# A change to a kernel

A Trainium2 kernel in raw Bass. Each change is traced through the code before it is run; then its result is given, and at the end why.

## The inputs

From the reference program:

~~~python
kernel_name = 'mk_dlrm_tower_d1_rec_r8_702ea5'
~~~

The reference program's inputs, by name, type and shape:

~~~text
r_dense_x: float32 [2048, 128]
ids: int32 [2048, 26]
tbl_0: float32 [1250, 128]
tbl_1: float32 [12500, 128]
tbl_2: float32 [1250, 128]
tbl_3: float32 [125000, 128]
tbl_4: float32 [1250, 128]
tbl_5: float32 [1250, 128]
tbl_6: float32 [1000, 128]
tbl_7: float32 [1000, 128]
tbl_8: float32 [12500, 128]
tbl_9: float32 [1000, 128]
tbl_10: float32 [1000, 128]
tbl_11: float32 [1000, 128]
tbl_12: float32 [1000, 128]
tbl_13: float32 [1250, 128]
tbl_14: float32 [12500, 128]
tbl_15: float32 [1000, 128]
tbl_16: float32 [1000, 128]
tbl_17: float32 [12500, 128]
tbl_18: float32 [12500, 128]
tbl_19: float32 [1000, 128]
tbl_20: float32 [12500, 128]
tbl_21: float32 [1250, 128]
tbl_22: float32 [1000, 128]
tbl_23: float32 [1250, 128]
tbl_24: float32 [1250, 128]
tbl_25: float32 [12500, 128]
W_top1: float32 [479, 512]
b_top1: float32 [512]
W_top2: float32 [512, 256]
b_top2: float32 [256]
W_top3: float32 [256, 1]
~~~

## The kernel

This version passes the check below.

~~~python
from contextlib import ExitStack
import concourse.bass as bass
from concourse import mybir
F32 = mybir.dt.float32
F32R = mybir.dt.float32r
I32 = mybir.dt.int32
ALU = mybir.AluOpType
ACT = mybir.ActivationFunctionType
B, D, F = 2048, 128, 26
NF = F + 1
H1, H2 = 512, 256
P = 128
SLOT = 32
TILE = P
PAIR = 2 * TILE
STEPS = B // PAIR
S4 = P // SLOT
GROUPS = TILE // S4
JB = 7
JS = S4 * JB
GW = 256
SETG = 4
SETS = GROUPS // SETG
N1, N2 = H1 // P, H2 // P
OH_FIELDS = (6, 7, 9, 10, 11, 12)
OH_ROWS = 1000
KT = 8
OH_P = OH_ROWS // KT
KH = KT // 2
NOH = len(OH_FIELDS)
ITEMS = [list(range(i, min(NOH, i + 2))) for i in range(0, NOH, 2)]
NI = len(ITEMS)
FILLS = [(i, k, 4 // len(tb)) for i, tb in enumerate(ITEMS) for k in range(0, KT, 4 // len(tb))]
NFILL = len(FILLS)
BUFS = 3
EARLY = NI - 1
EARLY_T = ITEMS[EARLY - 1][-1] + 1
AHEAD = 8
GATHERED = tuple(f for f in range(F) if f not in OH_FIELDS)
NG = len(GATHERED)
XS = NG
OS = NG + 1
SLOT_OF = GATHERED + (F,) + OH_FIELDS
QF = 4
QUAD_SLOTS = [range(XS, XS + 1)] + [range(v, v + QF) for v in range(0, NG, QF)]
QUADS = len(QUAD_SLOTS)
assert NG % QF == 0 and QUADS % 2 == 0 and NFILL % BUFS == 0 and NFILL == 12 and AHEAD == SETS
LATE = [("quad", 0), ("quad", 1), ("fill", 8), ("quad", 2), ("fill", 9), ("fill", 10), ("quad", 3), ("fill", 11),
        ("quad", 4), ("quad", 5)]
ALL_FILLS = [("fill", h) for h in range(AHEAD)]
LAST_PARTS = 12
L1_PARTS = SETS - 1
def tower_kernel(nc, x, ids, ids_oh, gathered, oh_tables, w1_pairs, w1_dense, w2, w3, b1, b2, out):
    ctx = ExitStack()
    with ctx:
        sb = lambda name, shape, dt=F32: ctx.enter_context(nc.sbuf_tensor(name, shape, dt))
        ps = lambda name, shape: ctx.enter_context(nc.psum_tensor(name, shape, F32))
        sem = lambda name: ctx.enter_context(nc.semaphore(name))
        ident = sb("ident", [P, P])
        first_row_i = sb("first_row_i", [P, 1], I32)
        first_row = sb("first_row", [P, 1])
        tab = sb("tab", [P, NOH, 2, KT, D], F32R)
        w1_sb = sb("w1_sb", [P, 2, JB + 1, H1], F32R)
        w2_sb = sb("w2_sb", [P, 2, N1, H2], F32R)
        w3_sb = sb("w3_sb", [P, N2])
        b1_sb = sb("b1_sb", [P, N1])
        b2_sb = sb("b2_sb", [P, N2])
        idx = [sb(f"idx{u}", [P, F], I32) for u in range(2)]
        rows = [sb(f"rows{u}", [P, NG + 1, D]) for u in range(2)]
        ids_b = sb("ids_b", [P, NOH, PAIR])
        onehot = [sb(f"onehot{r}", [P, 4 * PAIR], F32R) for r in range(BUFS)]
        emb = sb("emb", [P, GROUPS, 2, S4, SLOT], F32R)
        held = [sb("held0", [P, EARLY_T, TILE]),
                sb("held1", [P, NOH, TILE])]
        x_held = sb("x_held", [P, 2, S4, GROUPS], F32R)
        xz = sb("xz", [P, 2, 2, S4, GROUPS], F32R)
        gram = [sb(f"gram{u}", [P, JS, GROUPS]) for u in range(2)]
        zh = sb("zh", [P, 2, S4, JB, GROUPS], F32R)
        zl = sb("zl", [P, 2, S4, JB, GROUPS], F32R)
        h1 = sb("h1", [P, N1, PAIR])
        h1h = sb("h1h", [P, N1, PAIR], F32R)
        h1l = sb("h1l", [P, N1, PAIR], F32R)
        stage = sb("stage", [P, 512])
        h2 = h1[:, 0:N2, :]
        y_sb = sb("y_sb", [P, 2 * STEPS])
        y_rows = sb("y_rows", [2 * STEPS, TILE])
        turn = [nc.dram_tensor(f"turn{u}", (S4, SLOT, S4, JB * GROUPS), F32).ap() for u in range(2)]
        ps_t = [ps(f"ps_t{i}", [P, QF, TILE]) for i in range(2)]
        ps_g = [ps(f"ps_g{i}", [P, SETG, GW]) for i in range(2)]
        ps_m = [ps(f"ps_m{i}", [P, 2, PAIR]) for i in range(2)]
        consts_made = sem("consts_made")
        small_in = sem("small_in")
        chunk_in = [sem(f"chunk_in{r}") for r in range(10)]
        chunk_h = sem("chunk_h")
        chunk_l = sem("chunk_l")
        pads_zeroed = sem("pads_zeroed")
        room_seen = sem("room_seen")
        idx_in = [sem(f"idx_in{u}") for u in range(2)]
        ids_in = sem("ids_in")
        ids_less = sem("ids_less")
        x_in = [sem(f"x_in{u}") for u in range(2)]
        rows_in = [[sem(f"rows_in{u}_{k}") for k in range(QUADS)] for u in range(2)]
        onehot_made = sem("onehot_made")
        onehot_used = sem("onehot_used")
        item_out = sem("item_out")
        item_l = sem("item_l")
        held_h = sem("held_h")
        held_l = sem("held_l")
        quad_transposed = sem("quad_transposed")
        quad_h = sem("quad_h")
        quad_l = sem("quad_l")
        x_kept = sem("x_kept")
        set_done = sem("set_done")
        set_h = sem("set_h")
        set_moved = sem("set_moved")
        gram_out = [sem(f"gram_out{u}") for u in range(2)]
        z_in = [sem(f"z_in{u}") for u in range(2)]
        z_h = sem("z_h")
        z_l = sem("z_l")
        w1_done = sem("w1_done")
        h1_h = sem("h1_h")
        h1_l = sem("h1_l")
        w2_done = sem("w2_done")
        h2_made = sem("h2_made")
        w3_done = sem("w3_done")
        y_made = sem("y_made")
        y_turned = sem("y_turned")
        z_put = sem("z_put")
        last_zh = sem("last_zh")
        last_zl = sem("last_zl")
        rows_done = sem("rows_done")
        rows_made = sem("rows_made")
        rows_turned = sem("rows_turned")
        last_h1 = sem("last_h1")
        last_h1h = sem("last_h1h")
        last_h1l = sem("last_h1l")
        y_out = sem("y_out")
        block = ctx.enter_context(nc.Block())
        f32 = lambda ap: ap.bitcast(F32)
        x_t = x.rearrange("(t p) d -> t p d", p=TILE)
        ids_t = ids.rearrange("(t p) f -> t p f", p=TILE)
        ROWS_IN = 16 * QF
        fills_to = [max(h for h, f in enumerate(FILLS) if f[0] == i) + 1 for i in range(NI)]
        ends_item = {n - 1: i for i, n in enumerate(fills_to)}
        chunks = []
        for n in range(NOH):
            rows_of = oh_tables[n].rearrange("(p k) d -> p k d", k=KT)
            for a in range(2):
                ks = slice(KH * a, KH * (a + 1))
                chunks.append((rows_of[:, ks, :], OH_P, tab[0:OH_P, n, 0, ks, :], tab[0:OH_P, n, 1, ks, :]))
        TAB_CHUNKS = len(chunks)
        for jj in range(JB + 1):
            src = w1_pairs[:, jj, :] if jj < JB else w1_dense
            chunks.append((src, P, w1_sb[:, 0, jj, :], w1_sb[:, 1, jj, :]))
        for a in range(2):
            cs = slice(a * N1 // 2, (a + 1) * N1 // 2)
            chunks.append((w2[:, cs, :], P, w2_sb[:, 0, cs, :], w2_sb[:, 1, cs, :]))
        STAGES = [h1[:, 2 * x:2 * x + 2, :].rearrange("p a b -> p (a b)") for x in range(2)] + [stage[:]]
        NW = len(STAGES)
        STAGES += [g[:].rearrange("p j g -> p (j g)")[:, 0:512] for g in gram]
        STAGES += [rows[1][:, 4 * x:4 * x + 4, :].rearrange("p v d -> p (v d)") for x in range(NG // 4)]
        NS = len(STAGES)
        def stage_of(c):
            return c % NS if c < TAB_CHUNKS else (c - TAB_CHUNKS) % NW
        def chunks_in(c):
            before = [b for b in range(c) if stage_of(b) == stage_of(c)]
            return len(before) + 1, before[-1] + 1 if before else 0
        def staged(c):
            _, parts, hi, _ = chunks[c]
            at = STAGES[stage_of(c)][0:parts, :]
            return at if len(hi.shape) == 2 else at.rearrange("p (a b) -> p a b", a=hi.shape[1])
        def tables_beside(h):
            return range(2 * len(ITEMS[0]) * (h + 2) // 2, min(TAB_CHUNKS, 2 * len(ITEMS[0]) * (h + 3) // 2))
        def weights_beside(c):
            n = len(chunks) - TAB_CHUNKS
            return range(TAB_CHUNKS + n * c // SETS, TAB_CHUNKS + n * (c + 1) // SETS)
        LAST = STEPS - 1
        z_last = [onehot[part][:, 0:JB * TILE].rearrange("p (j b) -> p j b", b=TILE) for part in range(2)]
        z_value = gram[0][:].rearrange("p j g -> p (j g)").rearrange("p (j s g) -> p j s g", j=JB, s=S4)
        MOVES = [(s, q) for s in range(S4) for q in range(S4)]
        ACT_MOVES, POOL_MOVES = 6, 4
        def put_z(engine_copy, s, q):
            engine_copy(z_value[SLOT * q:SLOT * (q + 1), :, s, :],
                        gram[1][SLOT * s:SLOT * (s + 1), JB * q:JB * (q + 1), :]).then_inc(z_put, 1)
        def last_z(u):
            return z_value if u else f32(zl[:, 0]).rearrange("p s j g -> p j s g")
        def by_vector(part, a, b):
            return emb[:, :, part, :, a:b].rearrange("p g s f -> p f g s")
        def grouped(ap):
            return ap.rearrange("p f (g s) -> p f g s", s=S4)
        def columns(h):
            _, _, kb = FILLS[h]
            return onehot[h % BUFS][0:OH_P, :].rearrange("p (k n b) -> p k n b", k=kb, b=PAIR)
        @block.gpsimd
        def _(pool):
            nc.gpsimd.memset(ident[:], 0.0).then_inc(consts_made, 1)
            pool.wait_ge(consts_made, 1)
            nc.gpsimd.affine_select(out=ident[:], in_=ident[:], compare_op=ALU.not_equal, fill=1.0, base=0,
                                    pattern=[[-1, P]], channel_multiplier=1).then_inc(consts_made, 1)
            nc.gpsimd.iota(first_row_i[:], pattern=[[1, 1]], base=0, channel_multiplier=-KT).then_inc(consts_made, 1)
            def gather(t, first):
                for u in range(2):
                    pool.wait_ge(idx_in[u], 16 * t + 16)
                    if first and u == 1:
                        pool.wait_ge(chunk_l, TAB_CHUNKS)
                        pool.sem_inc(room_seen, 1)
                    for k in range(1, QUADS):
                        if not first:
                            pool.wait_ge(quad_transposed, 2 * QUADS * t - 2 * QUADS + QUADS * u + k + 1)
                            pool.sem_inc(room_seen, 1)
                        for v in QUAD_SLOTS[k]:
                            f = GATHERED[v]
                            pool.indirect_dma_start(
                                out=rows[u][:, v, :], out_offset=None, in_=gathered[v],
                                in_offset=bass.IndirectOffsetOnAxis(ap=idx[u][:, f:f + 1], axis=0),
                            ).then_inc(rows_in[u][k], 16)
            gather(0, True)
            with pool.Fori(1, STEPS) as t:
                gather(t, False)
            pool.wait_ge(set_moved, 2 * SETS * STEPS)
            pool.wait_ge(gram_out[0], 16 * S4 * STEPS)
            for s, q in MOVES[ACT_MOVES:ACT_MOVES + POOL_MOVES]:
                put_z(nc.gpsimd.tensor_copy, s, q)
        @block.sync
        def _(sp):
            def load_idx(t, u, first):
                if not first:
                    sp.wait_ge(rows_in[u][QUADS - 1], ROWS_IN * t)
                sp.dma_start(idx[u][:], ids_t[2 * t + u]).then_inc(idx_in[u], 16)
            def load_x(t, u, first):
                if not first:
                    sp.wait_ge(quad_transposed, 2 * QUADS * t - 2 * QUADS + QUADS * u + 1)
                sp.dma_start(rows[u][:, XS, :], x_t[2 * t + u]).then_inc(x_in[u], 16)
            def load_ids(t, first):
                if not first:
                    sp.wait_ge(onehot_made, NFILL * t)
                sp.dma_start(ids_b[:].bitcast(I32), ids_oh[:, bass.ts(t, PAIR)].partition_broadcast(P)
                             ).then_inc(ids_in, 16)
            def spread(t, u):
                sp.wait_ge(set_moved, 2 * SETS * t + SETS * (u + 1))
                for s in range(S4):
                    sp.dma_start(turn[u][:, :, s, :].rearrange("q i c -> i q c"),
                                 gram[u][SLOT * s:SLOT * (s + 1), :, :].rearrange("i (q j) g -> i q (j g)", q=S4)
                                 ).then_inc(gram_out[u], 16)
            def gather_z(t, u, first):
                if not first and u == 0:
                    sp.wait_ge(w1_done, 2 * t)
                sp.wait_ge(gram_out[u], 16 * S4 * t + 16 * S4)
                sp.dma_start(f32(zl[:, u]).rearrange("p s j g -> p (s j g)"),
                             turn[u].rearrange("q i s c -> (q i) (s c)")).then_inc(z_in[u], 16)
            def step(t, first, last):
                if not last:
                    load_idx(t + 1, 0, False)
                if not first:
                    spread(t - 1, 1)
                    gather_z(t - 1, 1, False)
                if not last:
                    load_x(t + 1, 0, False)
                    load_ids(t + 1, False)
                if first:
                    for c in range(TAB_CHUNKS, len(chunks)):
                        load_chunk(c)
                if not last:
                    load_idx(t + 1, 1, False)
                spread(t, 0)
                gather_z(t, 0, first)
                if not last:
                    load_x(t + 1, 1, False)
            def load_chunk(c):
                n, before = chunks_in(c)
                if before:
                    sp.wait_ge(chunk_l, before)
                sp.dma_start(staged(c), chunks[c][0]).then_inc(chunk_in[stage_of(c)], 16)
            load_idx(0, 0, True)
            load_chunk(0)
            load_ids(0, True)
            for c in range(1, TAB_CHUNKS):
                load_chunk(c)
                if c == 4:
                    load_idx(0, 1, True)
                    load_x(0, 0, True)
            load_x(0, 1, True)
            step(0, True, False)
            with sp.Fori(1, STEPS - 1) as t:
                step(t, False, False)
            step(STEPS - 1, False, True)
            sp.wait_ge(y_made, STEPS + 1)
            sp.dma_start(out.rearrange("(t p) o -> t (p o)", p=TILE), y_rows[:]).then_inc(y_out, 16)
            sp.wait_ge(y_out, 16)
        @block.scalar
        def _(act):
            def chunk(c):
                act.wait_ge(chunk_in[stage_of(c)], 16 * chunks_in(c)[0])
                nc.scalar.copy(chunks[c][2], staged(c)).then_inc(chunk_h, 1)
            def less(t):
                act.wait_ge(ids_in, 16 * t + 16)
                nc.scalar.activation(ids_b[:], ids_b[:].bitcast(I32), ACT.Identity,
                                     bias=first_row[:, 0:1]).then_inc(ids_less, 1)
            def item(t, i):
                act.wait_ge(onehot_used, NFILL * t + fills_to[i])
                a, n = ITEMS[i][0], len(ITEMS[i])
                nc.scalar.copy(held[1][:, a:a + n, :], ps_m[i % 2][:, 0:n, TILE:PAIR])
                src = ps_m[i % 2][:, 0:n, 0:TILE]
                if i < EARLY:
                    nc.scalar.copy(held[0][:, a:a + n, :], src).then_inc(item_out, 1)
                else:
                    nc.scalar.copy(by_vector(0, OS + a, OS + a + n), grouped(src)).then_inc(item_out, 1)
            def unhold(t, u):
                act.wait_ge(item_out, NI * t + (NI if u else EARLY))
                n = held[u].shape[1]
                nc.scalar.copy(by_vector(0, OS, OS + n), grouped(held[u][:])).then_inc(held_h, 1)
            def quad(t, u, k):
                m = QUADS * u + k
                act.wait_ge(quad_transposed, 2 * QUADS * t + m + 1)
                a, n = QUAD_SLOTS[k][0], len(QUAD_SLOTS[k])
                nc.scalar.copy(by_vector(0, a, a + n), grouped(ps_t[m % 2][:, 0:n])).then_inc(quad_h, 1)
            def move_set(t, u, c, first):
                act.wait_ge(set_done, 2 * SETS * t + SETS * u + c + 1)
                if c == 0 and not first:
                    act.wait_ge(gram_out[u], 16 * S4 * t)
                for s in range(S4):
                    ss = slice(SLOT * s, SLOT * (s + 1))
                    last = nc.scalar.activation(
                        gram[u][ss, 0:NF, SETG * c:SETG * (c + 1)].rearrange("p j g -> p g j"),
                        ps_g[c % 2][ss, :, JS * s:JS * s + NF], ACT.Copy, scale=0.5)
                last.then_inc(set_h, 1)
            def split_z(t, u):
                act.wait_ge(z_in[u], 16 * t + 16)
                nc.scalar.copy(zh[:, u], f32(zl[:, u])).then_inc(z_h, 1)
            def layer1(t, bank):
                act.wait_ge(w1_done, 2 * t + bank + 1)
                for i in range(2):
                    n = 2 * bank + i
                    for to in (h1, h1h):
                        last = nc.scalar.activation(to[:, n, :], ps_m[bank][:, i, :], ACT.Relu, bias=b1_sb[:, n:n + 1])
                    last.then_inc(h1_h, 1)
            def layer2(t):
                act.wait_ge(w2_done, t + 1)
                for n in range(N2):
                    last = nc.scalar.activation(h2[:, n, :], ps_m[1][:, n, :], ACT.Relu, bias=b2_sb[:, n:n + 1])
                last.then_inc(h2_made, 1)
            def step(t, first, last):
                if not first:
                    act.wait_ge(set_done, 2 * SETS * t)
                    act.wait_ge(x_kept, 2 * t)
                    act.wait_ge(held_l, 2 * t)
                for what, k in (ALL_FILLS if first else []) + LATE:
                    if what == "quad":
                        quad(t, 0, k)
                        if k == 1 and not first:
                            unhold(t, 0)
                    elif k in ends_item:
                        item(t, ends_item[k])
                        if first and ends_item[k] == EARLY - 1:
                            unhold(t, 0)
                if first:
                    act.wait_ge(chunk_l, TAB_CHUNKS)
                if not first:
                    split_z(t - 1, 1)
                for c in range(SETS):
                    move_set(t, 0, c, first)
                    if first:
                        for w in weights_beside(c):
                            chunk(w)
                    if c == 2 and not last:
                        less(t + 1)
                    if c == 4 and not first:
                        layer1(t - 1, 0)
                act.wait_ge(x_kept, 2 * t + 1)
                for k in range(QUADS):
                    quad(t, 1, k)
                    if k == 1:
                        unhold(t, 1)
                    if k == 3 and not first:
                        layer1(t - 1, 1)
                for c in range(SETS):
                    move_set(t, 1, c, first)
                    if c == 2 and not first:
                        layer2(t - 1)
                    if c == 3:
                        if last:
                            split_last_z(0)
                        else:
                            split_z(t, 0)
                    if not last and c == fills_to[0] + 1:
                        act.wait_ge(held_l, 2 * t + 2)
                        item(t + 1, 0)
                if not last:
                    item(t + 1, EARLY - 1)
            def split_last_z(u):
                if u == 0:
                    act.wait_ge(z_in[0], 16 * STEPS)
                    act.wait_ge(onehot_used, NFILL * STEPS)
                else:
                    act.wait_ge(set_moved, 2 * SETS * STEPS)
                    act.wait_ge(gram_out[0], 16 * S4 * STEPS)
                    for s, q in MOVES[:ACT_MOVES]:
                        put_z(nc.scalar.copy, s, q)
                    act.wait_ge(rows_done, 1)
                    act.wait_ge(z_put, len(MOVES))
                for js in (slice(0, JB // 2), slice(JB // 2, JB)):
                    nc.scalar.copy(z_last[0][:, js, :].rearrange("p j (s g) -> p j s g", s=S4),
                                   last_z(u)[:, js]).then_inc(last_zh, 1)
            def keep_rows(u):
                if u:
                    act.wait_ge(rows_turned, 1)
                act.wait_ge(rows_done, u + 1)
                nc.scalar.copy(stage[:], ps_m[u][:].rearrange("p a b -> p (a b)")).then_inc(rows_made, 1)
            def last_layer1(u):
                if u == 0:
                    act.wait_ge(w3_done, LAST)
                act.wait_ge(rows_turned, u + 1)
                for n in range(N1):
                    nc.scalar.activation(h1[:, n, TILE * u:TILE * (u + 1)], ps_t[u][:, n, :], ACT.Relu,
                                         bias=b1_sb[:, n:n + 1]).then_inc(last_h1, 1)
            for dst, src in ((b1_sb, b1), (b2_sb, b2), (w3_sb, w3)):
                act.dma_start(dst[:], src).then_inc(small_in, 16)
            act.wait_ge(consts_made, 4)
            chunk(0)
            less(0)
            for c in range(1, TAB_CHUNKS):
                chunk(c)
            act.wait_ge(small_in, 48)
            step(0, True, False)
            with act.Fori(1, STEPS - 1) as t:
                step(t, False, False)
            step(STEPS - 1, False, True)
            split_last_z(1)
            keep_rows(0)
            last_layer1(0)
            keep_rows(1)
            last_layer1(1)
            act.wait_ge(w2_done, STEPS)
            for n in range(N2):
                last = nc.scalar.activation(h2[:, n, :], ps_m[n][:, 0, :], ACT.Relu, bias=b2_sb[:, n:n + 1])
            last.then_inc(h2_made, 1)
        @block.vector
        def _(dve):
            def chunk(c):
                dve.wait_ge(chunk_h, c + 1)
                _, _, hi, lo = chunks[c]
                nc.vector.tensor_tensor(lo, staged(c), f32(hi), ALU.subtract).then_inc(chunk_l, 1)
            def fill(t, h, first):
                i, k0, kb = FILLS[h]
                if h == 0:
                    dve.wait_ge(ids_less, t + 1)
                if h >= BUFS or not first:
                    dve.wait_ge(onehot_used, NFILL * t + h - BUFS + 1)
                for k in range(kb):
                    a, n = ITEMS[i][0], len(ITEMS[i])
                    last = nc.vector.tensor_scalar(columns(h)[:, k], ids_b[0:OH_P, a:a + n, :], float(k0 + k), None,
                                                   ALU.is_equal)
                last.then_inc(onehot_made, 1)
            def item(t, i):
                dve.wait_ge(item_out, NI * t + i + 1)
                a, n = OS + ITEMS[i][0], OS + ITEMS[i][-1] + 1
                nc.vector.tensor_tensor(by_vector(1, a, n), grouped(ps_m[i % 2][:, 0:n - a, 0:TILE]),
                                        f32(by_vector(0, a, n)), ALU.subtract).then_inc(item_l, 1)
            def unhold(t, u):
                dve.wait_ge(held_h, 2 * t + u + 1)
                n = held[u].shape[1]
                nc.vector.tensor_tensor(by_vector(1, OS, OS + n), grouped(held[u][:]), f32(by_vector(0, OS, OS + n)),
                                        ALU.subtract).then_inc(held_l, 1)
            def quad(t, u, k):
                m = QUADS * u + k
                a, n = QUAD_SLOTS[k][0], QUAD_SLOTS[k][-1] + 1
                dve.wait_ge(quad_h, 2 * QUADS * t + m + 1)
                nc.vector.tensor_tensor(by_vector(1, a, n), grouped(ps_t[m % 2][:, 0:n - a]), f32(by_vector(0, a, n)),
                                        ALU.subtract).then_inc(quad_l, 1)
            def keep_x(t, u):
                dve.wait_ge(quad_l, 2 * QUADS * t + QUADS * u + 1)
                to = xz[:, :, 1] if u else x_held[:]
                nc.vector.tensor_copy(to.rearrange("p h s g -> p g h s"), f32(emb[:, :, :, :, XS])).then_inc(x_kept, 1)
            def unhold_x(t, first):
                if not first:
                    dve.wait_ge(w1_done, 2 * t)
                dve.wait_ge(x_kept, 2 * t + 1)
                nc.vector.tensor_copy(xz[:, :, 0], f32(x_held[:]))
            def move_set(t, u, c):
                dve.wait_ge(set_h, 2 * SETS * t + SETS * u + c + 1)
                for s in range(S4):
                    ss = slice(SLOT * s, SLOT * (s + 1))
                    to = gram[u][ss, 0:NF, SETG * c:SETG * (c + 1)].rearrange("p j g -> p g j")
                    last = nc.vector.tensor_tensor(to, ps_g[c % 2][ss, :, JS * (S4 + s):JS * (S4 + s) + NF], to, ALU.add)
                last.then_inc(set_moved, 1)
            def split_z(t, u):
                dve.wait_ge(z_h, 2 * t + u + 1)
                nc.vector.tensor_tensor(zl[:, u], f32(zl[:, u]), f32(zh[:, u]), ALU.subtract).then_inc(z_l, 1)
            def layer1(t, bank):
                for n in range(2 * bank, 2 * bank + 2):
                    dve.wait_ge(h1_h, N1 * t + n + 1)
                    nc.vector.tensor_tensor(h1l[:, n, :], h1[:, n, :], f32(h1h[:, n, :]), ALU.subtract).then_inc(h1_l, 1)
            def keep_y(t):
                dve.wait_ge(w3_done, t + 1)
                nc.vector.tensor_copy(y_sb[:, bass.ts(t, 2)], ps_m[1][:, 0, 0:2]).then_inc(y_made, 1)
            def step(t, first, last):
                if first:
                    for h in range(BUFS):
                        fill(t, h, True)
                else:
                    fill(t, NFILL - 2, False)
                for what, k in (ALL_FILLS if first else []) + LATE:
                    if what == "quad":
                        quad(t, 0, k)
                        if k == 1 and not first:
                            unhold(t, 0)
                        continue
                    if k + BUFS < NFILL:
                        fill(t, k + BUFS, first)
                    if k in ends_item and k >= AHEAD:
                        item(t, ends_item[k])
                    if first and k == fills_to[EARLY - 1] - 1:
                        unhold(t, 0)
                    if first:
                        for c in tables_beside(k):
                            chunk(c)
                keep_x(t, 0)
                if first:
                    for u in range(2):
                        nc.vector.memset(gram[u][:, NF:JS, :], 0.0)
                if not first:
                    split_z(t - 1, 1)
                for c in range(SETS):
                    move_set(t, 0, c)
                    if first:
                        for w in weights_beside(c):
                            chunk(w)
                    if c == 4 and not first:
                        layer1(t - 1, 0)
                    if c in (3, 4, 5) and not last:
                        fill(t + 1, c - 3, False)
                for k in range(QUADS):
                    quad(t, 1, k)
                    if k == 1:
                        unhold(t, 1)
                    if k == 3 and not first:
                        layer1(t - 1, 1)
                unhold_x(t, first)
                keep_x(t, 1)
                for c in range(SETS):
                    move_set(t, 1, c)
                    if not last and c > 0:
                        fill(t + 1, c + BUFS - 1, False)
                    if c == 3 and not first:
                        keep_y(t - 1)
                    if c == 3:
                        if last:
                            split_last_z(0)
                        else:
                            split_z(t, 0)
            def split_last_z(u):
                if u:
                    dve.wait_ge(set_moved, 2 * SETS * STEPS)
                    dve.wait_ge(gram_out[0], 16 * S4 * STEPS)
                    for s, q in MOVES[ACT_MOVES + POOL_MOVES:]:
                        put_z(nc.vector.tensor_copy, s, q)
                dve.wait_ge(last_zh, 2 * u + 2)
                nc.vector.tensor_tensor(z_last[1].rearrange("p j (s g) -> p j s g", s=S4), last_z(u),
                                        f32(z_last[0]).rearrange("p j (s g) -> p j s g", s=S4), ALU.subtract
                                        ).then_inc(last_zl, 1)
            def last_layer1(u):
                cs = slice(TILE * u, TILE * (u + 1))
                for n in range(N1):
                    dve.wait_ge(last_h1, N1 * u + n + 1)
                    nc.vector.tensor_copy(h1h[:, n, cs], h1[:, n, cs]).then_inc(last_h1h, 1)
                    dve.wait_ge(last_h1h, N1 * u + n + 1)
                    nc.vector.tensor_tensor(h1l[:, n, cs], h1[:, n, cs], f32(h1h[:, n, cs]), ALU.subtract
                                            ).then_inc(last_h1l, 1)
            nc.vector.memset(f32(emb[:, :, :, :, NF:SLOT].rearrange("p g h s f -> p (g h s) f")), 0.0
                             ).then_inc(pads_zeroed, 1)
            dve.wait_ge(consts_made, 3)
            nc.vector.tensor_copy(first_row[:], first_row_i[:]).then_inc(consts_made, 1)
            for c in range(2 * len(ITEMS[0])):
                chunk(c)
            step(0, True, False)
            with dve.Fori(1, STEPS - 1) as t:
                step(t, False, False)
            step(STEPS - 1, False, True)
            split_last_z(1)
            last_layer1(0)
            last_layer1(1)
            keep_y(STEPS - 1)
            dve.wait_ge(y_turned, 1)
            nc.vector.tensor_copy(y_rows[:].rearrange("t (g s) -> t s g", s=S4),
                                  ps_t[0][0:2 * STEPS, 0, :].rearrange("t (s g) -> t s g", s=S4)).then_inc(y_made, 1)
        @block.tensor
        def _(pe):
            def fill(t, h, first):
                i, k0, kb = FILLS[h]
                if i == 1 and h == fills_to[0] and not first:
                    pe.wait_ge(y_made, t - 1)
                if i >= 2 and h == fills_to[i - 1]:
                    pe.wait_ge(item_out, NI * t + i - 1)
                pe.wait_ge(onehot_made, NFILL * t + h + 1)
                for k in range(kb):
                    for n, tb in enumerate(ITEMS[i]):
                        for part in range(2):
                            last = nc.tensor.matmul(ps_m[i % 2][:, n, :], tab[0:OH_P, tb, part, k0 + k, :],
                                                    columns(h)[:, k, n, :], start=(k0, k, n, part) == (0, 0, 0, 0),
                                                    stop=(k0 + k, n, part) == (KT - 1, len(ITEMS[i]) - 1, 1),
                                                    skip_group_check=True)
                last.then_inc(onehot_used, 1)
            def quad(t, u, k, first):
                m = QUADS * u + k
                if m >= 2 or not first:
                    pe.wait_ge(quad_l, 2 * QUADS * t + m - 1)
                if k == 0:
                    pe.wait_ge(x_in[u], 16 * t + 16)
                else:
                    pe.wait_ge(rows_in[u][k], ROWS_IN * t + ROWS_IN)
                for i, v in enumerate(QUAD_SLOTS[k]):
                    last = nc.tensor.transpose(ps_t[m % 2][:, i, :], rows[u][:, v, :], ident[:])
                last.then_inc(quad_transposed, 1)
            def products(t, u, c, first):
                if c == 0:
                    pe.wait_ge(quad_l, 2 * QUADS * t + QUADS * (u + 1))
                    pe.wait_ge(held_l, 2 * t + u + 1)
                    if u == 0:
                        pe.wait_ge(item_l, (NI - EARLY) * t + NI - EARLY)
                if c >= 2 or u == 1 or not first:
                    pe.wait_ge(set_moved, 2 * SETS * t + SETS * u + c - 1)
                for i in range(SETG):
                    g = SETG * c + i
                    last = nc.tensor.matmul(ps_g[c % 2][:, i, 0:2 * S4 * JS],
                                            emb[:, g, 0].rearrange("p s f -> p (s f)"),
                                            emb[:, g, :, :, 0:JS].rearrange("p h s f -> p (h s) f"),
                                            start=True, stop=True)
                last.then_inc(set_done, 1)
            def terms(w, blocks, n):
                cols = slice(P * n, P * (n + 1))
                return [(w[:, wp, b, cols], v[vp]) for wp, vp in ((0, 0), (0, 1), (1, 0)) for b, v in enumerate(blocks)]
            z_blocks = [[v[:, :, :, jj, :].rearrange("p u s g -> p (u s) g") for v in (zh, zl)] for jj in range(JB)]
            z_blocks.append([xz[:, h].rearrange("p u s g -> p (u s g)") for h in range(2)])
            L1 = [(n, i, *lr) for n in range(N1) for i, lr in enumerate(terms(w1_sb, z_blocks, n))]
            per_block = len(L1) // N1
            def layer1(t, part, parts):
                if part == 0:
                    pe.wait_ge(z_l, 2 * t + 2)
                    pe.wait_ge(x_kept, 2 * t + 2)
                for n, i, lhs, rhs in L1[part * len(L1) // parts:(part + 1) * len(L1) // parts]:
                    last = nc.tensor.matmul(ps_m[n // 2][:, n % 2, :], lhs, rhs, start=i == 0, stop=i == per_block - 1)
                    if n % 2 and i == per_block - 1:
                        last.then_inc(w1_done, 1)
            def rows_layer1(u, part, parts):
                z = [[z_last[vp][:, jj, :] for vp in range(2)] for jj in range(JB)]
                z.append([xz[:, vp, u].rearrange("p s g -> p (s g)") for vp in range(2)])
                tt = [(v[vp], w1_sb[:, wp, b, :], vp) for wp, vp in ((0, 0), (1, 0), (0, 1)) for b, v in enumerate(z)]
                if part == 0:
                    pe.wait_ge(x_kept, 2 * STEPS)
                    if u:
                        pe.wait_ge(y_made, LAST)
                for i in range(part * len(tt) // parts, (part + 1) * len(tt) // parts):
                    lhs, rhs, vp = tt[i]
                    if i in (0, JB // 2):
                        pe.wait_ge(last_zh, 2 * u + (2 if i else 1))
                    if vp and not tt[i - 1][2]:
                        pe.wait_ge(last_zl, u + 1)
                    last = nc.tensor.matmul(ps_m[u][:].rearrange("p a b -> p (a b)"), lhs, rhs, start=i == 0,
                                            stop=i == len(tt) - 1)
                if part == parts - 1:
                    last.then_inc(rows_done, 1)
            def turn_rows(u):
                pe.wait_ge(rows_made, u + 1)
                for n in range(N1):
                    last = nc.tensor.transpose(ps_t[u][:, n, :], stage[:, P * n:P * (n + 1)], ident[:])
                last.then_inc(rows_turned, 1)
            def last_layer2():
                for c in range(N1):
                    pe.wait_ge(last_h1l, N1 + c + 1)
                    for n in range(N2):
                        cols = slice(P * n, P * (n + 1))
                        for i, (w, v) in enumerate(((0, h1h), (0, h1l), (1, h1h))):
                            last = nc.tensor.matmul(ps_m[n][:, 0, :], w2_sb[:, w, c, cols], v[:, c, :],
                                                    start=(c, i) == (0, 0), stop=(c, i) == (N1 - 1, 2))
                last.then_inc(w2_done, 1)
            def layer2(t, n):
                if n == 0:
                    pe.wait_ge(h1_l, N1 * t + N1)
                tt = terms(w2_sb, [(h1h[:, c, :], h1l[:, c, :]) for c in range(N1)], n)
                for i, (lhs, rhs) in enumerate(tt):
                    last = nc.tensor.matmul(ps_m[1][:, n, :], lhs, rhs, start=i == 0, stop=i == len(tt) - 1)
                if n == N2 - 1:
                    last.then_inc(w2_done, 1)
            def layer3(t):
                pe.wait_ge(h2_made, t + 1)
                for u in range(2):
                    for n in range(N2):
                        last = nc.tensor.matmul(ps_m[1][:, 0, u:u + 1], h2[:, n, TILE * u:TILE * (u + 1)],
                                                w3_sb[:, n:n + 1], start=n == 0, stop=n == N2 - 1)
                last.then_inc(w3_done, 1)
            def step(t, first, last):
                for what, k in (ALL_FILLS if first else []) + LATE:
                    if what == "quad":
                        quad(t, 0, k, first)
                    elif what == "fill":
                        if first and FILLS[k][1] == 0:
                            pe.wait_ge(chunk_l, 2 * ITEMS[FILLS[k][0]][-1] + 2)
                        fill(t, k, True)
                for c in range(SETS):
                    if 2 <= c and not first:
                        layer1(t - 1, c - 2, L1_PARTS)
                    products(t, 0, c, first)
                for k in range(QUADS):
                    quad(t, 1, k, first)
                    if k == 1 and not first:
                        layer1(t - 1, L1_PARTS - 1, L1_PARTS)
                    if k == 5 and not first:
                        layer2(t - 1, 0)
                for c in range(SETS):
                    products(t, 1, c, first)
                    if not last and c > 0:
                        fill(t + 1, c - 1, first)
                    if c == 1 and not first:
                        layer2(t - 1, 1)
                    if c == 3 and not first:
                        layer3(t - 1)
                    if last and c >= SETS // 2:
                        rows_layer1(0, c - SETS // 2, LAST_PARTS)
                if not last:
                    fill(t + 1, SETS - 1, first)
            pe.wait_ge(consts_made, 3)
            pe.wait_ge(pads_zeroed, 1)
            pe.wait_ge(small_in, 48)
            step(0, True, False)
            pe.wait_ge(chunk_l, len(chunks))
            with pe.Fori(1, STEPS - 1) as t:
                step(t, False, False)
            step(STEPS - 1, False, True)
            for part in range(SETS // 2, LAST_PARTS):
                rows_layer1(0, part, LAST_PARTS)
            turn_rows(0)
            rows_layer1(1, 0, 1)
            turn_rows(1)
            last_layer2()
            layer3(STEPS - 1)
            pe.wait_ge(y_made, STEPS)
            nc.tensor.transpose(ps_t[0][0:2 * STEPS, 0, :], y_sb[:], ident[:]).then_inc(y_turned, 1)
def kernel(**inputs):
    import numpy as np
    import concourse.bacc as bacc
    from concourse.bass_utils import run_bass_kernel_spmd
    arrays = {name: np.ascontiguousarray(a) for name, a in inputs.items()}
    arrays["ids_oh"] = np.ascontiguousarray(arrays["ids"][:, list(OH_FIELDS)].T)
    w1 = arrays.pop("W_top1")
    pairs = NF * (NF - 1) // 2
    row = np.zeros((NF, NF), np.int64)
    a, b = np.triu_indices(NF, k=1)
    row[a, b] = row[b, a] = np.arange(pairs)
    i, j = np.nonzero(~np.eye(NF, dtype=bool))
    vec = np.array(SLOT_OF)
    laid = np.zeros((S4, SLOT, JB, H1), w1.dtype)
    laid[j // JB, i, j % JB] = w1[row[vec[i], vec[j]]]
    arrays["w1_pairs"] = laid.reshape(P, JB, H1)
    arrays["w1_dense"] = np.ascontiguousarray(w1[pairs:])
    arrays["w2"] = np.ascontiguousarray(arrays.pop("W_top2").reshape(N1, P, H2).transpose(1, 0, 2))
    arrays["w3"] = np.ascontiguousarray(arrays.pop("W_top3").reshape(N2, P).T)
    arrays["b1"] = np.ascontiguousarray(arrays.pop("b_top1").reshape(N1, P).T)
    arrays["b2"] = np.ascontiguousarray(arrays.pop("b_top2").reshape(N2, P).T)
    nc = bacc.Bacc("TRN2", target_bir_lowering=False, num_devices=1)
    ap = {name: nc.dram_tensor(name, a.shape, mybir.dt.from_np(a.dtype), kind="ExternalInput").ap()
          for name, a in arrays.items()}
    out = nc.dram_tensor("y", (B, 1), F32, kind="ExternalOutput").ap()
    tower_kernel(nc, ap["r_dense_x"], ap["ids"], ap["ids_oh"], [ap[f"tbl_{f}"] for f in GATHERED],
                 [ap[f"tbl_{f}"] for f in OH_FIELDS], ap["w1_pairs"], ap["w1_dense"],
                 ap["w2"], ap["w3"], ap["b1"], ap["b2"], out)
    return run_bass_kernel_spmd(nc, [arrays], core_ids=[0]).results[0]["y"]
~~~

## The check

Each version is built for the chip and then run in the instruction-level simulator with its race detector on. The run must end, and the outputs must be finite and agree with the reference within bounds. A version can fail by a data race, a semaphore race, a deadlock, NaN or inf, wrong values, a read of memory that it has not written, or a refusal by the build. The simulator fills memory that was never written with NaN and refuses most reads of bytes that still belong to an earlier tile.

## Change 1, to the kernel above

~~~diff
--- before.py
+++ after.py
@@ -48,7 +48,6 @@
 LATE = [("quad", 0), ("quad", 1), ("fill", 8), ("quad", 2), ("fill", 9), ("fill", 10), ("quad", 3), ("fill", 11),
         ("quad", 4), ("quad", 5)]
 ALL_FILLS = [("fill", h) for h in range(AHEAD)]
-LAST_PARTS = 12
 L1_PARTS = SETS - 1
 def tower_kernel(nc, x, ids, ids_oh, gathered, oh_tables, w1_pairs, w1_dense, w2, w3, b1, b2, out):
     ctx = ExitStack()
@@ -178,7 +177,8 @@
         z_last = [onehot[part][:, 0:JB * TILE].rearrange("p (j b) -> p j b", b=TILE) for part in range(2)]
         z_value = gram[0][:].rearrange("p j g -> p (j g)").rearrange("p (j s g) -> p j s g", j=JB, s=S4)
         MOVES = [(s, q) for s in range(S4) for q in range(S4)]
-        ACT_MOVES, POOL_MOVES = 6, 4
+        ACT_MOVES, POOL_MOVES = 7, 2
+        ps_rows = [ps_m[0][:].rearrange("p a b -> p (a b)"), ps_g[0][:, 0:2, :].rearrange("p a b -> p (a b)")]
         def put_z(engine_copy, s, q):
             engine_copy(z_value[SLOT * q:SLOT * (q + 1), :, s, :],
                         gram[1][SLOT * s:SLOT * (s + 1), JB * q:JB * (q + 1), :]).then_inc(z_put, 1)
@@ -364,7 +364,7 @@
                             chunk(w)
                     if c == 2 and not last:
                         less(t + 1)
-                    if c == 4 and not first:
+                    if c == 4 and not first and not last:
                         layer1(t - 1, 0)
                 act.wait_ge(x_kept, 2 * t + 1)
                 for k in range(QUADS):
@@ -372,10 +372,10 @@
                     if k == 1:
                         unhold(t, 1)
                     if k == 3 and not first:
-                        layer1(t - 1, 1)
+                        layer1(t - 1, 0 if last else 1)
                 for c in range(SETS):
                     move_set(t, 1, c, first)
-                    if c == 2 and not first:
+                    if c == 2 and not first and not last:
                         layer2(t - 1)
                     if c == 3:
                         if last:
@@ -405,7 +405,7 @@
                 if u:
                     act.wait_ge(rows_turned, 1)
                 act.wait_ge(rows_done, u + 1)
-                nc.scalar.copy(stage[:], ps_m[u][:].rearrange("p a b -> p (a b)")).then_inc(rows_made, 1)
+                nc.scalar.copy(stage[:], ps_rows[u]).then_inc(rows_made, 1)
             def last_layer1(u):
                 if u == 0:
                     act.wait_ge(w3_done, LAST)
@@ -425,7 +425,9 @@
             with act.Fori(1, STEPS - 1) as t:
                 step(t, False, False)
             step(STEPS - 1, False, True)
+            layer1(STEPS - 2, 1)
             split_last_z(1)
+            layer2(STEPS - 2)
             keep_rows(0)
             last_layer1(0)
             keep_rows(1)
@@ -525,7 +527,7 @@
                     if first:
                         for w in weights_beside(c):
                             chunk(w)
-                    if c == 4 and not first:
+                    if c == 4 and not first and not last:
                         layer1(t - 1, 0)
                     if c in (3, 4, 5) and not last:
                         fill(t + 1, c - 3, False)
@@ -534,14 +536,14 @@
                     if k == 1:
                         unhold(t, 1)
                     if k == 3 and not first:
-                        layer1(t - 1, 1)
+                        layer1(t - 1, 0 if last else 1)
                 unhold_x(t, first)
                 keep_x(t, 1)
                 for c in range(SETS):
                     move_set(t, 1, c)
                     if not last and c > 0:
                         fill(t + 1, c + BUFS - 1, False)
-                    if c == 3 and not first:
+                    if c == 3 and not first and not last:
                         keep_y(t - 1)
                     if c == 3:
                         if last:
@@ -576,7 +578,9 @@
             with dve.Fori(1, STEPS - 1) as t:
                 step(t, False, False)
             step(STEPS - 1, False, True)
+            layer1(STEPS - 2, 1)
             split_last_z(1)
+            keep_y(STEPS - 2)
             last_layer1(0)
             last_layer1(1)
             keep_y(STEPS - 1)
@@ -647,16 +651,17 @@
                 tt = [(v[vp], w1_sb[:, wp, b, :], vp) for wp, vp in ((0, 0), (1, 0), (0, 1)) for b, v in enumerate(z)]
                 if part == 0:
                     pe.wait_ge(x_kept, 2 * STEPS)
-                    if u:
-                        pe.wait_ge(y_made, LAST)
+                    if u == 0:
+                        pe.wait_ge(h1_l, N1 * LAST - N1 + 2)
+                    else:
+                        pe.wait_ge(set_moved, 2 * SETS * STEPS)
                 for i in range(part * len(tt) // parts, (part + 1) * len(tt) // parts):
                     lhs, rhs, vp = tt[i]
                     if i in (0, JB // 2):
                         pe.wait_ge(last_zh, 2 * u + (2 if i else 1))
                     if vp and not tt[i - 1][2]:
                         pe.wait_ge(last_zl, u + 1)
-                    last = nc.tensor.matmul(ps_m[u][:].rearrange("p a b -> p (a b)"), lhs, rhs, start=i == 0,
-                                            stop=i == len(tt) - 1)
+                    last = nc.tensor.matmul(ps_rows[u], lhs, rhs, start=i == 0, stop=i == len(tt) - 1)
                 if part == parts - 1:
                     last.then_inc(rows_done, 1)
             def turn_rows(u):
@@ -689,6 +694,7 @@
                                                 w3_sb[:, n:n + 1], start=n == 0, stop=n == N2 - 1)
                 last.then_inc(w3_done, 1)
             def step(t, first, last):
+                parts = 2 * L1_PARTS if last else L1_PARTS
                 for what, k in (ALL_FILLS if first else []) + LATE:
                     if what == "quad":
                         quad(t, 0, k, first)
@@ -698,24 +704,24 @@
                         fill(t, k, True)
                 for c in range(SETS):
                     if 2 <= c and not first:
-                        layer1(t - 1, c - 2, L1_PARTS)
+                        layer1(t - 1, c - 2, parts)
                     products(t, 0, c, first)
                 for k in range(QUADS):
                     quad(t, 1, k, first)
                     if k == 1 and not first:
-                        layer1(t - 1, L1_PARTS - 1, L1_PARTS)
-                    if k == 5 and not first:
+                        layer1(t - 1, L1_PARTS - 1, parts)
+                    if k == 5 and not first and not last:
                         layer2(t - 1, 0)
                 for c in range(SETS):
                     products(t, 1, c, first)
                     if not last and c > 0:
                         fill(t + 1, c - 1, first)
-                    if c == 1 and not first:
+                    if c == 1 and not first and not last:
                         layer2(t - 1, 1)
-                    if c == 3 and not first:
+                    if c == 3 and not first and not last:
                         layer3(t - 1)
-                    if last and c >= SETS // 2:
-                        rows_layer1(0, c - SETS // 2, LAST_PARTS)
+                    if last and c > 0:
+                        layer1(t - 1, L1_PARTS + c - 1, parts)
                 if not last:
                     fill(t + 1, SETS - 1, first)
             pe.wait_ge(consts_made, 3)
@@ -726,10 +732,13 @@
             with pe.Fori(1, STEPS - 1) as t:
                 step(t, False, False)
             step(STEPS - 1, False, True)
-            for part in range(SETS // 2, LAST_PARTS):
-                rows_layer1(0, part, LAST_PARTS)
+            rows_layer1(0, 0, 1)
+            for n in range(N2):
+                layer2(STEPS - 2, n)
+            rows_layer1(1, 0, 2)
+            layer3(STEPS - 2)
             turn_rows(0)
-            rows_layer1(1, 0, 1)
+            rows_layer1(1, 1, 2)
             turn_rows(1)
             last_layer2()
             layer3(STEPS - 1)
~~~

### Trace

1. The diff, hunk by hunk.
   - `LAST_PARTS` is removed.
   - `ACT_MOVES, POOL_MOVES` goes from 6, 4 to 7, 2. This shares out the 16 `put_z` copies and touches `z_put`.
   - `ps_rows` is new: `ps_m[0]`, and half of `ps_g[0]`.
   - Scalar `step`: `layer1` at c == 4 is skipped in the last step, k == 3 takes bank 0 there, and `layer2` at c == 2 is skipped.
   - `keep_rows` reads `ps_rows[u]`.
   - Scalar tail: `layer1(STEPS - 2, 1)` is added before `split_last_z(1)`, and `layer2(STEPS - 2)` after it.
   - Vector `step`: the same shifts, and `keep_y` is skipped in the last step. The tail gains `layer1(STEPS - 2, 1)` and `keep_y(STEPS - 2)`.
   - `rows_layer1`: the `y_made` wait is replaced by an `h1_l` wait (u = 0) and a `set_moved` wait (u = 1). The target is `ps_rows[u]`.
   - Tensor `step`: `parts` is 14 in the last step, `layer2` and `layer3` are skipped there, and `layer1` parts 7 to 13 go beside `products(t, 1, c)`.
   - Tensor tail: reordered, with `layer2(6, n)`, `layer3(6)` and a split `rows_layer1(1, ...)`.

2. Constants. STEPS is 2048/256 = 8, so the last t is 7. SETS = 8, QUADS = 6, L1_PARTS = 7 and NFILL = 12. No use of `LAST_PARTS` remains, since both users are rewritten. The moves are 7 + 2 + 7 = 16, which matches `act.wait_ge(z_put, len(MOVES))`.

3. New operands. `ps_g[0]` is [128, 4, 256] fp32, 4 KiB per partition, two banks. The slice `[:, 0:2, :]` merges to 512 contiguous fp32, 2 KiB, one bank. One matmul output may fill one bank, as the Trainium skill's PSUM page states, so the shape is legal. PSUM totals 2 + 4 + 2 = 8 banks, unchanged.

4. Does the 14-way split cover L1 once? `L1` has 4 × 24 = 96 entries. In the last step parts 0 to 5 run at c = 2..7 of u = 0, part 6 runs after quad k == 1, and parts 7 to 13 run after `products(7, 1, c)` for c = 1..7. Part 6 ends at 7·96/14 = 48, the end of n = 1, so `w1_done` rises to 13 there. The end of n = 3 is entry 95, in part 13, which follows `products(7, 1, 7)`. `w1_done` therefore reaches 14 only after that set. Coverage is complete.

5. Scalar at k == 3 in the last step: `layer1(6, 0)` waits `w1_done >= 2*6 + 0 + 1 = 13`. Part 6 stands after quad 1 on the tensor queue, and scalar's `quad(7, 1, 3)` needs tensor quad 3, which is later still. So 13 is reached there without a circle. Vector's `layer1(6, 0)` waits on `h1_h` 25 and 26, supplied by that call.

6. `w1_done` was moved later for its value 14, so every waiter for 14 needs checking. There are three.
   - Scalar `layer1(6, 1)` in the tail, after `step(7)`.
   - Sync `gather_z(7, 0)`: `if not first and u == 0: sp.wait_ge(w1_done, 2 * t)`, which is 14.
   - Vector `unhold_x(7, False)`: `if not first: dve.wait_ge(w1_done, 2 * t)`, also 14.

   In the version before, bank 1 finished in part 6 beside quad 1 of u = 1, ahead of all of these. The question is whether the two waits inside `step(7)` can now be met.

7. Vector's order in `step(7)`: quads of u = 1, then `unhold_x(t, first)`, then `keep_x(t, 1)`, then the loop with `move_set(t, 1, c)`. Neither `unhold_x` nor its call is changed. Vector therefore issues no `move_set(7, 1, 0)` until `w1_done` is 14. Its queue is strict FIFO by the Trainium skill, and the wait sits in its program, so nothing behind it passes.

8. Tensor on the other side. `products(7, 1, c)` has `pe.wait_ge(set_moved, 2*SETS*t + SETS*u + c - 1)`.
   - c = 0: 112 + 8 − 1 = 119. Vector's u = 0 loop raises `set_moved` to 120, so it is met. The other waits at c == 0 are `quad_l >= 96` and `held_l >= 16`, both produced before `unhold_x`.
   - c = 1: 120, met. Part 7 of `layer1` then runs.
   - c = 2: 121. Only `move_set(7, 1, 0)` on vector can supply the 121st increment.

   Tensor stops there with parts 8 to 13 unissued, so `w1_done` stays at 13.

9. Can anything else raise `w1_done` or `set_moved`? `w1_done` is incremented only in tensor's `layer1`, under `n % 2 and i == per_block - 1`: twice per t, so 12 for t = 0..5, and 13 with n = 1 of t = 6. `set_moved` is incremented only by vector's `move_set`. Vector waits for 14 while tensor waits for 121, and each needs the other. The circle closes with no dependence on timing.

10. A second circle exists even without the first. Scalar's `split_last_z(0)` at c == 3 waits `z_in[0] >= 128`, the eighth `gather_z` on u = 0, which waits for `w1_done` 14. Scalar could then not do `move_set(7, 1, 4)`, so tensor would stop at c = 6, where 125 is needed. Part 13 would again be out of reach.

11. Could a race be met before the stall? The layer-1 writes into `ps_m[0]` in step 7 start after `products(7, 0, 0)`, which waits `item_l`, so item 2 has been read out. The bank-1 writes into `ps_m[1]` begin with part 7. Its earlier reader `keep_y(5)` was awaited by `fill(7, 4)` through `y_made >= 6`, and item 1 was read out before `held_l` 15. h1 and h1h are rewritten by scalar after `w1_done` 13, and on tensor that follows `layer3(5)` and `layer2(5)` in program order, with matmuls completing in that order. No race appears in the executed prefix.

12. The tail (`rows_layer1(0, 0, 1)`, `layer2(6, n)`, the use of `ps_g[0]` after `set_moved` 128) is never reached. `rows_layer1(0)` would wait `h1_l >= 4*7 - 4 + 2 = 26`, which is consistent with `layer1(6, 0)`, but this no longer decides anything.

13. Weighing. The build rules look satisfied and the first seven steps keep the old schedule. In step 7 vector should hold at `unhold_x` for `w1_done` 14 and tensor at `products(7, 1, 2)` for `set_moved` 121, on every schedule. The forecast is a deadlock.

Verdict before the run: it deadlocks (chance of passing: 2 in 100).

### Result

The version deadlocked.

~~~text
DeadlockException: Deadlock detected!
simulate(): machine quiescent with 48 timeline(s) still parked — deadlock:
  core 0 I-1047: parked on SemWait { wait: SyncWait { sync_type: semaphore, id: 144, ant_name: Some("set_done"), wait_mode: sem_ge_imm, wait_value: Some(123), wait_reg: None }, receive_overhead_ns: 8 }
  core 0 I-1728: parked on SemWait { wait: SyncWait { sync_type: semaphore, id: 153, ant_name: Some("w1_done"), wait_mode: sem_ge_imm, wait_value: Some(14), wait_reg: None }, receive_overhead_ns: 11 }
  core 0 I-2881: parked on SemWait { wait: SyncWait { sync_type: semaphore, id: 146, ant_name: Some("set_moved"), wait_mode: sem_ge_imm, wait_value: Some(121), wait_reg: None }, receive_overhead_ns: 29 }
[cut]
~~~

## Trying a fix

Steps 6 to 10 already found the fault: `w1_done` 14 and `set_moved` 121 are the printed waits of `unhold_x(7, False)` and `products(7, 1, 2)`. The repair defers vector's `xz` rewrites and, against the second circle, both `split_last_z(0)` calls until layer 1 ends, keeping the waits protecting `xz` and `zl`.

~~~diff
--- before.py
+++ after.py
@@ -378,9 +378,6 @@
                     if c == 2 and not first and not last:
                         layer2(t - 1)
-                    if c == 3:
-                        if last:
-                            split_last_z(0)
-                        else:
-                            split_z(t, 0)
+                    if c == 3 and not last:
+                        split_z(t, 0)
                     if not last and c == fills_to[0] + 1:
                         act.wait_ge(held_l, 2 * t + 2)
@@ -427,4 +424,5 @@
             step(STEPS - 1, False, True)
             layer1(STEPS - 2, 1)
+            split_last_z(0)
             split_last_z(1)
             layer2(STEPS - 2)
@@ -538,6 +536,7 @@
                     if k == 3 and not first:
                         layer1(t - 1, 0 if last else 1)
-                unhold_x(t, first)
-                keep_x(t, 1)
+                if not last:
+                    unhold_x(t, first)
+                    keep_x(t, 1)
                 for c in range(SETS):
                     move_set(t, 1, c)
@@ -546,9 +545,6 @@
                     if c == 3 and not first and not last:
                         keep_y(t - 1)
-                    if c == 3:
-                        if last:
-                            split_last_z(0)
-                        else:
-                            split_z(t, 0)
+                    if c == 3 and not last:
+                        split_z(t, 0)
             def split_last_z(u):
                 if u:
@@ -580,4 +576,7 @@
             step(STEPS - 1, False, True)
             layer1(STEPS - 2, 1)
+            unhold_x(STEPS - 1, False)
+            keep_x(STEPS - 1, 1)
+            split_last_z(0)
             split_last_z(1)
             keep_y(STEPS - 2)
~~~

All eight `move_set(7, 1, c)` calls can now run, so tensor reaches part 13 and raises `w1_done` to 14. That releases `gather_z(7, 0)` and the deferred work. `x_kept` still ends at 16, and `last_zh` and `last_zl` keep their totals. The risk is the tail, hidden until now: `rows_layer1`, `layer2(6, n)` and the reuse of `ps_g[0]`. Its waits appear to form no circle and to cover each reuse, so a pass is likely. Chance of passing: 88 in 100.

The patched version passed the check.

The run confirms that the deferred `xz` copies and the deferred `split_last_z(0)` calls break both circles, and that the tail runs clean in the simulator; the patched version was not run on a chip. The patch cures the fault. It gives up splitting the last u = 0 block beside the last products. Landing the last `gather_z` outside `zl[:, 0]` could keep that overlap. No hunk was tested alone.

## Why change 1 failed

The rule comes from the code: a wait must not stand ahead of work that its own increment needs.

In the first kernel, part 6 of 7 finished bank 1 beside quad 1 of u = 1, ahead of `unhold_x` and of every set of u = 1.

A chip would hang as well, since the circle is in the program's own waits; the Trainium skill's page on hangs names unsatisfiable semaphore waits as a cause.

The trace in hindsight. The forecast of a deadlock was right, and steps 7 and 8 decided it. The printed `set_done` wait for 123 is scalar's `move_set(7, 1, 2)`, 112 + 8 + 3, and fits the same stop.

Step 10's second circle was not reached in the failing run. The patched version keeps the `w1_done` wait of the last `gather_z`, and avoids that circle by taking `split_last_z(0)` out of the loop on both engines. Step 11's finding of no race before the stall fits the message as printed. The tail of step 12 was not run in the failing version; in the patched version it ran and passed.

To carry over. When the producer of a semaphore's increment is moved later, list every wait, on all engines, that needs that increment, and check that none stands ahead of work that the producer, in its new place, itself waits for, directly or through other engines.
